# A change to a kernel

A Trainium2 kernel in Tile. Each change is traced through the code before it is run; then its result is given, and at the end why.

## The inputs

The reference program's inputs, by name, type and shape:

~~~text
L0_attn_x: float32 [2, 2048, 256]
L0_attn_Wq: float32 [3, 256, 256]
L0_attn_bq: float32 [3, 256]
L0_attn_Wk: float32 [3, 256, 256]
L0_attn_bk: float32 [3, 256]
L0_attn_Wv: float32 [3, 256, 256]
L0_attn_bv: float32 [3, 256]
L0_attn_Wo: float32 [3, 256, 256]
L0_attn_bo: float32 [3, 256]
L0_attn_omega: float32 [3, 16, 8]
L0_attn_ln1_g: float32 [3, 256]
L0_attn_ln1_b: float32 [3, 256]
L0_attn_ln2_g: float32 [3, 256]
L0_attn_ln2_b: float32 [3, 256]
L0_attn_W1: float32 [3, 256, 1024]
L0_attn_bf1: float32 [3, 1024]
L0_attn_W2: float32 [3, 1024, 256]
L0_attn_bf2: float32 [3, 256]
L0_ffn_wqkv: float32 [2, 256, 1536]
L0_ffn_q_scale: float32 [2, 64]
L0_ffn_k_scale: float32 [2, 64]
L0_ffn_wo: float32 [2, 512, 256]
L0_ffn_ln_g: float32 [2, 256]
L0_ffn_ln_b: float32 [2, 256]
L0_ffn_w1: float32 [2, 256, 1364]
L0_ffn_b1: float32 [2, 1364]
L0_ffn_w2: float32 [2, 682, 256]
L0_ffn_b2: float32 [2, 256]
L0_c: float32 [2, 256]
L0_wmod: float32 [256, 1536]
~~~

## The kernel

This version passes the check below. Parts that the changes do not touch are left out, as marked.

~~~python
from contextlib import ExitStack
import concourse.bass as bass
import concourse.tile as tile
from concourse import mybir
from concourse._compat import with_exitstack
F32 = mybir.dt.float32
AF = mybir.ActivationFunctionType
ALU = mybir.AluOpType
AX = mybir.AxisListType
PSUM = bass.MemoryType.PSUM
P = 128
KT = 2
TB = 512
NCH = TB // P
TA = 256
NCA = TA // P
EPS = 1e-5
C_ID, C_CAUS, C_MEAN, C_NH, C_HM, C_HM2, C_WIN, C_END = 0, 128, 256, 384, 512, 520, 536, 792
V_C = 0
V_A = 4
VA = {"bq": 0, "bk": 2, "bo": 4, "g1": 6, "b1": 8, "g2": 10, "b2": 12, "bf1": 14, "bf2": 22}
VA_N = 24
V_F = V_A + 3 * VA_N
# ... lines 24 to 30 stand in the diff
    x_in = t["x"]
    B, S, D = x_in.shape
    NB = S // TB
    LA = t["Wq"].shape[0]
    DFF = t["W1"].shape[2]
    NF = DFF // P
    LF = t["wqkv"].shape[0]
    INNER = t["wo"].shape[1]
    HID = t["w2"].shape[1]
    NH = 8
    const = ctx.enter_context(tc.tile_pool(name="const", bufs=1))
    xdram = ctx.enter_context(tc.tile_pool(name="xdram", bufs=1, space=bass.MemoryType.DRAM))
    cst = const.tile([P, C_END], F32, name="cst")
    nc.sync.dma_start(cst, t["consts"])
    vec = const.tile([P, V_END], F32, name="vec")
    nc.sync.dma_start(vec, t["vecs"])
    ident = cst[:, C_ID : C_ID + P]
    caus = cst[:, C_CAUS : C_CAUS + P]
    mean_w = cst[:, C_MEAN : C_MEAN + P]
# ... lines 50 to 52 left out
    win = cst[:, C_WIN : C_WIN + 256]
    eps_t = const.tile([P, 1], F32, name="eps_t")
    nc.gpsimd.memset(eps_t, EPS)
    mhalf = const.tile([P, 16], F32, name="mhalf")
    nc.gpsimd.memset(mhalf, -0.5)
    mod = const.tile([P, 6, KT, B], F32, name="mod")
    omt = const.tile([P, LA, 8, 2, 8], F32, name="omt")
    bvb = const.tile([P, LA, D], F32, name="bvb")
    nc.gpsimd.dma_start(bvb, t["bv"].partition_broadcast(P))
    R_G0, R_B0, R_GE, R_BE = 0, B, 2 * B, 3 * B
    R_G1 = 4 * B
    R_B1, R_G2, R_B2 = R_G1 + LA, R_G1 + 2 * LA, R_G1 + 3 * LA - 1
    NROW = R_G1 + 4 * LA - 2
    nc.scalar.preload_act_table_set("natural_log_exp_and_others")
    def by_readiness(chains):
        live, now = [[at, i, g] for i, (g, at) in enumerate(chains)], 0.0
        while live:
            e = min(live)
            step = next(e[2], None)
            if step is None:
                live.remove(e)
# ... lines 74 to 123 stand in the diff
            for b in range(B)
            for n in range(NB)
        }
    xmid = parked("x", [P, NCH, D])
    hmid = parked("h", [P, KT, TB])
    with ExitStack() as c1:
        wp = c1.enter_context(tc.tile_pool(name="wA", bufs=1))
        psum = c1.enter_context(tc.tile_pool(name="psA", bufs=1, space=PSUM))
        brow = wp.tile([P, NROW, D], F32, name="brow")
        def mm_tile(name):
            return psum.tile([P, TB], F32, tag="mm", name=name, bufs=2)
        with tc.tile_pool(name="pro", bufs=1) as pro:
            wmod = pro.tile([P, KT, 6 * D], F32, name="wmod")
            nc.scalar.dma_start(wmod, t["wmod"].rearrange("(k p) n -> p k n", p=P))
            om_rep = pro.tile([P, LA, 8], F32, name="om_rep")
            for h in range(8):
                nc.gpsimd.dma_start(om_rep[16 * h : 16 * h + 16], t["omega"].rearrange("l d m -> d l m"))
            W = {}
            for l in range(LA):
                for n, (name, kts, width) in enumerate(
                    (("Wq", KT, D), ("Wk", KT, D), ("Wv", KT, D), ("Wo", KT, D), ("W1", KT, DFF), ("W2", NF, D))
                ):
                    w = wp.tile([P, kts, width], F32, name=f"{name}{l}")
# ... lines 147 to 150 left out
            cv = vec[:, V_C : V_C + KT * B]
            sg = pro.tile([P, KT * B], F32, name="sg")
            nc.scalar.activation(sg, cv, AF.Exp, scale=-1.0)
            nc.vector.tensor_scalar(sg, sg, 1.0, None, ALU.add)
            nc.vector.reciprocal(sg, sg)
            nc.vector.tensor_tensor(sg, sg, cv, ALU.mult)
            pm = mm_tile("pm")
            for m in range(6 * KT):
                for kt in range(KT):
                    nc.tensor.matmul(
                        pm[:, m * B : (m + 1) * B],
                        wmod[:, kt, m * P : (m + 1) * P],
                        sg[:, kt * B : (kt + 1) * B],
# ... lines 164 to 166 left out
            nc.vector.tensor_copy(mod.rearrange("p a k b -> p (a k b)"), pm[:, : 6 * KT * B])
            for i in (1, 4):
                nc.vector.tensor_scalar(mod[:, i], mod[:, i], 1.0, None, ALU.add)
            for i in (2, 5):
                sgn = pro.tile([P, KT, B], F32, name=f"sgn{i}")
                nc.vector.tensor_scalar(sgn, mod[:, i], 0.0, 2.0, ALU.is_ge, ALU.mult)
                nc.vector.tensor_scalar(sgn, sgn, -1.0, None, ALU.add)
                neg = pro.tile([P, KT, B], F32, name=f"neg{i}")
                nc.vector.tensor_scalar(neg, mod[:, i], -1.0, None, ALU.mult)
                nc.vector.tensor_tensor(neg, neg, mod[:, i], ALU.max)
                nc.vector.tensor_scalar(neg, neg, 0.25, None, ALU.max)
                nc.vector.tensor_tensor(mod[:, i], sgn, neg, ALU.mult)
            cols = pro.tile([P, NROW, KT], F32, name="cols")
            def col(i, *parts):
                op = parts[2] if len(parts) > 2 else ALU.add
                if len(parts) == 1:
                    nc.vector.tensor_copy(cols[:, i, :], parts[0])
                else:
                    nc.vector.tensor_tensor(cols[:, i, :], parts[0], parts[1], op)
            def va(l, name):
                o = V_A + l * VA_N + VA[name]
                return vec[:, o : o + KT]
# ... lines 189 to 191 left out
            for l in range(LA - 1):
                col(R_G2 + l, va(l, "g2"))
                col(R_B2 + l, va(l, "b2"), va(l + 1, "bo"))
# ... lines 195 to 199 left out
            for i in range(0, NROW, 2):
# ... lines 201 to 207 left out
                tp = mm_tile("rowtp").rearrange("p (a c) -> p a c", c=P)
# ... lines 209 to 219 left out
        work = c1.enter_context(tc.tile_pool(name="workA", bufs=2))
        rp = c1.enter_context(tc.tile_pool(name="rA", bufs=2))
        fp = c1.enter_context(tc.tile_pool(name="featA", bufs=2))
        sp = c1.enter_context(tc.tile_pool(name="smallA", bufs=2))
        def normed(src):
# ... lines 225 to 229 left out
            rs = sp.tile([P, NCA], F32, tag="rs", name="rs")
# ... lines 231 to 238 left out
        def turned(dn, dst, gain, bias):
            tp = mm_tile("ntp").rearrange("p (k c) -> p k c", k=KT)
            for kt in range(KT):
                for c in range(NCA):
                    nc.tensor.transpose(
                        tp[:, kt, c * P : (c + 1) * P], dn[:, c, kt * P : (kt + 1) * P], ident
                    )
            for kt in range(KT):
                nc.scalar.activation(dst[:, kt, :], tp[:, kt, :], AF.Identity, bias=bias(kt), scale=gain(kt))
        def scaled(dn, gi, bi, plus=None):
            r = work.tile([P, NCA, D], F32, tag="res", name="res", bufs=5)
            add = brow[:, bi, :].unsqueeze(1).to_broadcast([P, NCA, D])
            if plus is not None:
                nc.gpsimd.tensor_tensor(plus, plus, add, ALU.add)
                add = plus
# ... lines 254 to 260 left out
        par = rp.tile([P, 2], F32, tag="par", name="par", bufs=1)
        nc.vector.tensor_reduce(par, hmask.rearrange("p (i q) -> p q i", q=2), AX.X, ALU.add)
        vpads = [
            rp.tile([P, NCA, 8, 4, 16], F32, tag=f"vp{i}", name=f"vp{i}", bufs=1) for i in range(2)
# ... lines 265 to 267 left out
        turn = [0]
        def favor_layer(b, n, l, h, hres):
            va = V_A + l * VA_N
            def v(name, i=0):
                return vec[:, va + VA[name] + i : va + VA[name] + i + 1]
            om = omt[:, l].rearrange("p h s m -> p (h s m)")
            xs, xq = {}, {}
            for wn, bn in (("Wq", "bq"), ("Wk", "bk")):
                pq = mm_tile("pq").rearrange("p (g c) -> p g c", g=KT)
# ... lines 277 to 344 left out
            def scores(c):
                cs = slice(c * P, (c + 1) * P)
                scs = [psum.tile([P, KT, 2, P], F32, tag="sc", name="sc", bufs=4) for _ in range(4)]
                for g in range(KT):
                    for i in range(4):
                        rs_ = slice(32 * i, 32 * i + 32)
# ... lines 351 to 376 left out
            sm = sp.tile([P, NCA, KT, P], F32, tag="sum", name="sum", bufs=1)
# ... lines 378 to 386 left out
            else:
                half = sp.tile([P, KT, P], F32, tag="stm", name="sth")
# ... lines 389 to 405 left out
            rr = sp.tile([P, NCA * KT, P], F32, tag="rr", name="rr", bufs=1)
# ... lines 407 to 412 left out
            for c in range(NCA):
                cs = slice(c * P, (c + 1) * P)
                st = states[c]
                for g in range(KT):
                    if st is not None:
                        nc.tensor.matmul(
                            nd[:, g, cs], st[:, g, :], qf[:, g, cs], start=True, stop=False,
                            skip_group_check=True,
                        )
                    for q in range(2):
                        for i in range(4):
                            nc.tensor.matmul(
# ... lines 425 to 429 left out
                                skip_group_check=True,
# ... lines 431 to 435 left out
            rt = mm_tile("rt").rearrange("p (g c) -> p g c", g=KT)
# ... lines 437 to 439 left out
            rb = fp.tile([P, KT, TA], F32, tag="rb", name="rb", bufs=1)
# ... lines 441 to 445 left out
            po = mm_tile("po").rearrange("p (c d) -> p c d", c=NCA)
            for c in range(NCA):
# ... lines 448 to 455 left out
                nc.vector.tensor_tensor(s[:, c, :], po[:, c, :], hres[:, c, :], ALU.add)
            dn = normed(s)
            yield 1.8, 4.5
            h1 = hp.tile([P, KT, TA], F32, tag="h1", name="h1", bufs=2)
            turned(dn, h1, lambda k: v("g1", k), lambda k: v("b1", k))
            hres = scaled(dn, R_G1 + l, R_B1 + l)
            yield 0.5, 1.3
            acc = psum.tile([P, NCA, D], F32, tag="acc", name="acc", bufs=1)
            fr = {}
            for f in range(NF + 1):
                if f < NF:
                    pf = psum.tile([P, TA], F32, tag="sc", name="pf", bufs=4)
# ... lines 468 to 476 left out
                    nc.scalar.activation(fr[f], pf, AF.Relu, bias=v("bf1", f))
                if f > 0:
                    for c in range(NCA):
                        nc.tensor.matmul(
                            acc[:, c, :],
# ... lines 482 to 485 left out
                            skip_group_check=True,
                        )
                if f == 0:
                    yield 0.9, 0.6
                elif f < NF:
                    yield 1.8, 0.0
            s = work.tile([P, NCA, D], F32, tag="s", name="s2")
            for c in range(NCA):
                nc.vector.tensor_tensor(s[:, c, :], acc[:, c, :], hres[:, c, :], ALU.add)
            dn = normed(s)
            yield 0.9, 4.5
# ... lines 497 to 499 left out
            turned(dn, h2, lambda k: v("g2", k), lambda k: v("b2", k))
            hres = scaled(dn, R_G2 + l, R_B2 + l)
            yield 0.5, 1.3
            return h2, hres
        def favor_stack(b):
            for n in range(S // TA):
                xin = work.tile([P, NCA, D], F32, tag="xin", name="xin")
# ... lines 507 to 510 left out
                yield 0.0, 5.0
                h = hp.tile([P, KT, TA], F32, tag="h", name="h0")
                turned(dn, h, lambda k: mod[:, 1, k, b : b + 1], lambda k: mod[:, 0, k, b : b + 1])
                hres = scaled(dn, R_G0 + b, R_B0 + b)
                yield 0.5, 1.3
                for l in range(LA):
                    h, hres = yield from favor_layer(b, n, l, h, hres)
                x1 = scaled(h, R_GE + b, R_BE + b, xin)
                at = n * NCA % NCH
                blk = b, n * TA // TB
                nc.sync.dma_start(xmid[blk][:, at : at + NCA, :], x1)
                dn = normed(x1)
                yield 0.0, 9.0
                hm = hp.tile([P, KT, TA], F32, tag="hm", name="hm", bufs=1)
                turned(dn, hm, lambda k: mod[:, 4, k, b : b + 1], lambda k: mod[:, 3, k, b : b + 1])
                nc.sync.dma_start(hmid[blk][:, :, at * P : at * P + TA], hm)
# ... lines 527 to 537 stand in the diff
            return psum.tile([P, TB], F32, tag="mm", name=name, bufs=2)
        def new_stream(b, n, before):
            s = strm.tile([P, 2 * TB + 1], F32, tag="s", name=f"s_{b}_{n}")
            if before is None:
                nc.gpsimd.memset(s[:, TB : TB + 1], 0.0)
            else:
                nc.gpsimd.tensor_copy(s[:, TB : TB + 1], before[:, 2 * TB : 2 * TB + 1])
# ... lines 545 to 843 stand in the diff
    "Wk": "L0_attn_Wk",
    "Wv": "L0_attn_Wv",
    "Wo": "L0_attn_Wo",
    "W1": "L0_attn_W1",
    "W2": "L0_attn_W2",
    "bv": "L0_attn_bv",
    "omega": "L0_attn_omega",
    "wmod": "L0_wmod",
    "wqkv": "L0_ffn_wqkv",
    "wo": "L0_ffn_wo",
    "w1": "L0_ffn_w1",
    "w2": "L0_ffn_w2",
    "q_scale": "L0_ffn_q_scale",
    "k_scale": "L0_ffn_k_scale",
}
def _consts():
# ... lines 860 to 872 left out
def _rope(S, dh=64, window=128):
    import numpy as np
    f = np.float32
    half = np.arange(0, dh, 2, dtype=f)
    inv = f(1.0) / np.power(f(10000.0), half / f(dh))
    pos = np.arange(S, dtype=f)
    fr = pos[:, None] * inv[None, :]
    fr = np.concatenate([fr, fr], -1)
    base = (half + f(0.4 * dh)) / f(1.4 * dh)
    power = (pos - f(S // 2)) / f(window // 2)
    scale = np.power(base[None, :], power[:, None])
    scale = np.concatenate([scale, scale], -1)
    sgn = np.where(np.arange(dh) < dh // 2, f(-1.0), f(1.0))
    out = []
    for v in (np.cos(fr), np.sin(fr) * sgn):
        qk = np.stack([v * scale * f(8.0), v / scale], 1).astype(f)
        out.append(np.ascontiguousarray(qk.reshape(S // P, P, 2, dh).transpose(1, 0, 2, 3)))
    return out
def _vecs(inp):
# ... lines 892 to 898 left out
    for kt in range(KT):
        for b in range(c.shape[0]):
            v[:, V_C + kt * c.shape[0] + b] = c[b, kt * P : (kt + 1) * P]
    names = {
        "bq": "bq", "bk": "bk", "bo": "bo", "g1": "ln1_g", "b1": "ln1_b",
        "g2": "ln2_g", "b2": "ln2_b", "bf1": "bf1", "bf2": "bf2",
    }
    for l in range(3):
        for n, src in names.items():
            put(V_A + l * VA_N + VA[n], inp["L0_attn_" + src][l])
    for l in range(2):
        o = V_F + l * VF_N
        put(o + VF["lg"], inp["L0_ffn_ln_g"][l])
        put(o + VF["lb"], inp["L0_ffn_ln_b"][l])
# ... lines 913 to 918 left out
def kernel(**inputs):
# ... lines 920 to 932 left out
    shape = inp["L0_attn_x"].shape
# ... lines 934 to 938 left out
~~~

## The check

Each version is built for the chip and then run in the instruction-level simulator with its race detector on. The run must end, and the outputs must be finite and agree with the reference within bounds. A version can fail by a data race, a semaphore race, a deadlock, NaN or inf, wrong values, a read of memory that it has not written, or a refusal by the build. The simulator fills memory that was never written with NaN and refuses most reads of bytes that still belong to an earlier tile. Tile gives a tile its slot at its first write; tiles of one tag take their slots in the order in which the code first writes them, while other ready work may be reordered; a deadlock over slots is found when the kernel is built. The race detector takes semaphore waits and drains, with what follows from them, as order. Queue order serves between TensorE's matmuls and transposes, except in the row-tile case below; on another engine it does not order a compute instruction's write after an earlier compute instruction's read, whatever the distance. It also counts as data races, when nothing orders them, two engines on one PSUM bank and 32-partition quadrant, reads included; two matmuls from different row tiles of one tiling mode into one bank and quadrant; and two Pool instructions in which different Q7 cores both read or both write the same 16 partitions, the cores being counted from each operand's start partition. A wait on an engine's compute instruction covers its earlier compute instructions. Most reads of SBUF or PSUM bytes last written under another tensor's name are refused, padding included.

## Change 1, to the kernel above

~~~diff
--- before.py
+++ after.py
@@ -24,7 +24,7 @@
 VF = {"lg": 0, "lb": 2, "b1a": 4, "b1g": 10, "b2": 16}
 VF_N = 18
 V_END = V_F + 2 * VF_N
-HID_CH = [114] * 5 + [112]
+HID_CH = [128] * 5 + [42]
 @with_exitstack
 def block_kernel(ctx: ExitStack, tc: tile.TileContext, t: dict, out: bass.AP):
     nc = tc.nc
@@ -74,50 +74,18 @@
                 continue
             now = max(now, e[0]) + step[0]
             e[0] = now + step[1]
-    def pipelined(chains, lag):
-        chains, live = iter(chains), []
-        while True:
-            if not live or (len(live) == 1 and live[0][1] >= lag):
-                g = next(chains, None)
-                if g is not None:
-                    live.append([g, 0])
-                elif not live:
-                    return
+    def woven(chains):
+        chains, live, newest = iter(chains), [], None
+        coming = next(chains, None)
+        while coming or live:
+            if coming and (newest is None or newest not in live or newest[1] >= coming[1]):
+                newest = [coming[0], 0]
+                live.append(newest)
+                coming = next(chains, None)
             for e in list(live):
                 e[1] += 1
                 if next(e[0], live) is live:
                     live.remove(e)
-    def staggered(chains, lag):
-        chains, live, turn = iter(chains), [], 0
-        while True:
-            if turn % lag == 0:
-                g = next(chains, None)
-                if g is not None:
-                    live.append(g)
-            if not live:
-                return
-            turn += 1
-            live = [g for g in live if next(g, live) is not live]
-    def layer_norm(src, dst, gain, bias, psum_tile, work, rpool):
-        n = src.shape[2]
-        def mean_of(v, name):
-            m = psum_tile(name)[:, :n]
-            for kt in range(KT):
-                nc.tensor.matmul(m, mean_w, v[:, kt, :], start=(kt == 0), stop=(kt == KT - 1))
-            return m
-        mean = mean_of(src, "mean")
-        d = work.tile([P, KT, n], F32, tag="w4", name="ln_d")
-        nc.vector.tensor_tensor(d, src, mean.unsqueeze(1).to_broadcast([P, KT, n]), ALU.subtract)
-        sq = work.tile([P, KT, n], F32, tag="w4", name="ln_sq")
-        nc.scalar.activation(sq, d, AF.Square)
-        yield
-        var = mean_of(sq, "var")
-        rs = rpool.tile([P, n], F32, tag="rs", name="ln_rs")
-        nc.scalar.activation(rs, var, AF.Ln, bias=eps_t)
-        nc.scalar.activation(rs, rs, AF.Exp, scale=-0.5)
-        nc.vector.tensor_tensor(d, d, rs.unsqueeze(1).to_broadcast([P, KT, n]), ALU.mult)
-        for kt in range(KT):
-            nc.vector.tensor_scalar(dst[kt], d[:, kt, :], gain(kt), bias(kt), ALU.mult, ALU.add)
     def parked(name, shape):
         return {
             (b, n): xdram.tile(shape, F32, tag=f"{name}{b}{n}", name=f"{name}{b}{n}")
@@ -527,11 +495,9 @@
                 yield 0.5, 0.0
         by_readiness([(favor_stack(0), 0.0), (favor_stack(1), 22.0)])
     with ExitStack() as c2:
-        strm = c2.enter_context(tc.tile_pool(name="strm", bufs=B * NB + 1))
-        hnp = c2.enter_context(tc.tile_pool(name="hn", bufs=2))
+        strm = c2.enter_context(tc.tile_pool(name="strm", bufs=2 * B * NB))
         wp = c2.enter_context(tc.tile_pool(name="wF", bufs=1))
         work = c2.enter_context(tc.tile_pool(name="workF", bufs=8))
-        rp = c2.enter_context(tc.tile_pool(name="rF", bufs=2))
         ap_ = c2.enter_context(tc.tile_pool(name="attF", bufs=2))
         psum = c2.enter_context(tc.tile_pool(name="psF", bufs=1, space=PSUM))
         def mm2(name):
@@ -545,299 +511,381 @@
             return s
         def rows(s):
             return [s[:, :TB], s[:, TB + 1 :]]
-        cur = {}
-        for n in range(NB):
-            for b in range(B):
-                s = new_stream(b, n, cur.get((b, n - 1)))
+        entry = {}
+        for b in range(B):
+            for n in range(NB):
+                s = new_stream(b, n, entry.get((b, n - 1)))
                 for kt in range(KT):
                     nc.sync.dma_start(rows(s)[kt], hmid[b, n][:, kt, :])
-                cur[b, n] = s
-        for l in range(LF):
-            vf = V_F + l * VF_N
-            def v(name, i=0, rows_=P, vf=vf):
-                return vec[:rows_, vf + VF[name] + i : vf + VF[name] + i + 1]
+                entry[b, n] = s
+        nt = S // P
+        NFH = len(HID_CH)
+        def load_attn(l):
             wqkv = wp.tile([P, KT, 3 * INNER], F32, tag="wqkv", name="wqkv")
             nc.sync.dma_start(wqkv, t["wqkv"][l].rearrange("(k p) n -> p k n", p=P))
-            wo = wp.tile([P, INNER // P, D], F32, tag="wo", name="wo")
-            nc.scalar.dma_start(wo, t["wo"][l].rearrange("(k p) n -> p k n", p=P))
-            rc = wp.tile([P, S // P, 2, 64], F32, tag="rc", name="rc")
+            rsn = wp.tile([P, nt, 2, 64], F32, tag="rsn", name="rsn")
+            nc.scalar.dma_start(rsn, t["rope_s"])
+            rc = wp.tile([P, nt, 2, 64], F32, tag="rc", name="rc")
             nc.sync.dma_start(rc, t["rope_c"])
-            rsn = wp.tile([P, S // P, 2, 64], F32, tag="rsn", name="rsn")
-            nc.scalar.dma_start(rsn, t["rope_s"])
             qks = wp.tile([P, 2, 64], F32, tag="qks", name="qks")
             nc.gpsimd.dma_start(qks[:, 0, :], t["q_scale"][l].partition_broadcast(P))
             nc.gpsimd.dma_start(qks[:, 1, :], t["k_scale"][l].partition_broadcast(P))
-            w1 = wp.tile([P, KT, 2 * HID], F32, tag="w1", name="w1")
-            nc.sync.dma_start(w1, t["w1"][l].rearrange("(k p) n -> p k n", p=P))
-            w2 = wp.tile([HID_CH[0], len(HID_CH), D], F32, tag="w2", name="w2")
-            nfull = HID_CH[0] * (len(HID_CH) - 1)
-            nc.scalar.dma_start(
-                w2[:, : len(HID_CH) - 1, :],
-                t["w2"][l, :nfull, :].rearrange("(k p) n -> p k n", p=HID_CH[0]),
-            )
-            nc.scalar.dma_start(w2[: HID_CH[-1], len(HID_CH) - 1, :], t["w2"][l, nfull:, :])
-            nt = S // P
-            nc.vector.tensor_tensor(rc, rc, qks.unsqueeze(1).to_broadcast([P, nt, 2, 64]), ALU.mult)
+            wo = wp.tile([P, INNER // P, D], F32, tag="wo", name="wo")
+            nc.scalar.dma_start(wo, t["wo"][l].rearrange("(k p) n -> p k n", p=P))
+            return wqkv, rc, rsn, qks, wo
+        def scale_tables(rc, rsn, qks):
             for hf in range(2):
-                nc.vector.tensor_tensor(
+                nc.gpsimd.tensor_tensor(
                     rsn[:, :, :, 32 * hf : 32 * hf + 32],
                     rsn[:, :, :, 32 * hf : 32 * hf + 32],
                     qks[:, :, 32 * (1 - hf) : 32 * (1 - hf) + 32].unsqueeze(1).to_broadcast([P, nt, 2, 32]),
                     ALU.mult,
                 )
-            keys, vals, mid = {}, {}, {}
-            def attn_tile(b, n, c):
-                s = cur[b, n]
-                ti = n * NCH + c
-                qk = work.tile([P, 2, NH, 64], F32, tag="w4", name="qk")
-                vt = ap_.tile([P, INNER], F32, tag="v", name="vt", bufs=5)
-                def project(i):
-                    pq = mm2("pqkv")
+            nc.vector.tensor_tensor(rc, rc, qks.unsqueeze(1).to_broadcast([P, nt, 2, 64]), ALU.mult)
+        AW, GW = HID_CH[0] * (NFH - 1), HID_CH[-1]
+        G_AT = 64
+        def load_mlp(l):
+            w1 = wp.tile([P, KT, 2 * AW + P], F32, tag="w1", name="w1")
+            src = t["w1"][l].rearrange("(k p) n -> p k n", p=P)
+            nc.gpsimd.memset(w1[:, :, 2 * AW + GW : 2 * AW + G_AT], 0.0)
+            for dst, at, w in (
+                (0, 0, AW), (AW, HID, AW), (2 * AW, AW, GW), (2 * AW + G_AT, HID + AW, GW)
+            ):
+                nc.sync.dma_start(w1[:, :, dst : dst + w], src[:, :, at : at + w])
+            w2 = wp.tile([P, NFH, D], F32, tag="w2", name="w2")
+            nc.scalar.dma_start(
+                w2[:, : NFH - 1, :], t["w2"][l, :AW, :].rearrange("(k p) n -> p k n", p=P)
+            )
+            nc.scalar.dma_start(w2[:GW, NFH - 1, :], t["w2"][l, AW:, :])
+            return w1, w2
+        win_r = wp.tile([P, 2 * P], F32, name="win_r")
+        for i in range(2):
+            nc.gpsimd.tensor_copy(win_r[:, i * P : (i + 1) * P], win[:, (1 - i) * P : (2 - i) * P])
+        attn_w = {0: load_attn(0)}
+        mlp_w = {0: load_mlp(0)}
+        scale_tables(*attn_w[0][1:4])
+        streams = [entry, {}]
+        mids = [{}, {}]
+        keys, vals = {}, {}
+        def v(l, name, i=0, rows_=P):
+            o = V_F + l * VF_N + VF[name] + i
+            return vec[:rows_, o : o + 1]
+        def attn_tile(l, b, n, c):
+            cur, mid = streams[l], mids[l]
+            wqkv, rc, rsn, _, wo = attn_w[l]
+            if l > 0 and (b, n, c) == (0, 1, 0):
+                mlp_w[l] = load_mlp(l)
+            s = cur[b, n]
+            ti = n * NCH + c
+            qk = work.tile([P, 2, NH, 64], F32, tag="w4", name="qk")
+            vt = ap_.tile([P, INNER], F32, tag="v", name="vt", bufs=5)
+            def project(i):
+                pq = mm2("pqkv")
+                for kt in range(KT):
+                    nc.tensor.matmul(
+                        pq,
+                        s[:, kt * TB + c * P : kt * TB + (c + 1) * P],
+                        wqkv[:, kt, i * INNER : (i + 1) * INNER],
+                        start=(kt == 0),
+                        stop=(kt == KT - 1),
+                    )
+                nc.scalar.copy(vt if i == 2 else qk[:, i].rearrange("p h d -> p (h d)"), pq)
+            project(0)
+            yield
+            project(1)
+            rot = work.tile([P, 2, NH, 64], F32, tag="w4", name="rot")
+            for hf in range(2):
+                lo, hi = 32 * hf, 32 * (1 - hf)
+                nc.gpsimd.tensor_tensor(
+                    rot[:, :, :, lo : lo + 32],
+                    qk[:, :, :, hi : hi + 32],
+                    rsn[:, ti, :, lo : lo + 32].unsqueeze(2).to_broadcast([P, 2, NH, 32]),
+                    ALU.mult,
+                )
+            sq = work.tile([P, 2 * NH, 64], F32, tag="w4", name="sq")
+            nc.scalar.activation(sq, qk.rearrange("p i h d -> p (i h) d"), AF.Square)
+            ss = ap_.tile([P, 2 * NH], F32, tag="ss", name="ss")
+            nc.vector.tensor_reduce(ss, sq, AX.X, ALU.add)
+            nc.vector.tensor_scalar(ss, ss, 1e-24, None, ALU.max)
+            nc.gpsimd.tensor_tensor(ss, ss, mhalf, ALU.pow)
+            yield
+            project(2)
+            nc.vector.tensor_tensor(
+                qk, qk, rc[:, ti].unsqueeze(2).to_broadcast([P, 2, NH, 64]), ALU.mult
+            )
+            nc.gpsimd.tensor_tensor(qk, qk, rot, ALU.add)
+            yield
+            qk3 = qk.rearrange("p i h d -> p (i h) d")
+            nc.vector.tensor_tensor(qk3, qk3, ss.unsqueeze(2).to_broadcast([P, 2 * NH, 64]), ALU.mult)
+            yield
+            yield
+            if ti == 0:
+                keys[l, b] = ap_.tile([P, NH // 2, 4, P], F32, tag="kT", name="kT", bufs=1)
+            kT = keys[l, b]
+            qT = ap_.tile([P, NH // 2, P], F32, tag="qT", name="qT")
+            for i in range(2):
+                tp = psum.tile([P, NH // 2, P], F32, tag="tr", name="tp", bufs=3)
+                flat = qk[:, i].rearrange("p h d -> p (h d)")
+                for pr in range(NH // 2):
+                    nc.tensor.transpose(tp[:, pr, :], flat[:, pr * P : (pr + 1) * P], ident)
+                if i == 0:
+                    nc.scalar.copy(qT, tp)
+                else:
+                    nc.vector.tensor_copy(kT[:, :, ti % 4, :], tp)
+            vals[l, b, ti] = vt
+            nj = 1 if ti == 0 else 2
+            kw = nj * P
+            at = ti % 4
+            if nj == 1:
+                around, slots, wm = [ti], slice(0, 1), win[:, P:]
+            elif at == 0:
+                around, slots, wm = [ti, ti - 1], slice(0, 4, 3), win_r
+            else:
+                around, slots, wm = [ti - 1, ti], slice(at - 1, at + 1), win
+            yield
+            mx = ap_.tile([P, NH], F32, tag="mx", name="mx")
+            sm = ap_.tile([P, NH], F32, tag="sum", name="sum")
+            probs = []
+            for hg in range(2):
+                pm = work.tile([P, 4, kw], F32, tag="w4", name="pm")
+                probs.append(pm)
+                sp_ = psum.tile([P, 2, TB], F32, tag="sim", name="sim", bufs=1)
+                for pp in range(2):
+                    pr = 2 * hg + pp
+                    for par in range(2):
+                        rs_ = slice(64 * par, 64 * par + 64)
+                        nc.tensor.matmul(
+                            sp_[:, par, pp * 256 : pp * 256 + kw],
+                            qT[rs_, pr, :],
+                            kT[rs_, pr, slots, :],
+                            start=True,
+                            stop=True,
+                        )
+                for pp in range(2):
+                    for par in range(2):
+                        hd = 4 * hg + 2 * pp + par
+                        nc.vector.tensor_tensor_reduce(
+                            pm[:, hd - 4 * hg, :],
+                            sp_[:, par, pp * 256 : pp * 256 + kw],
+                            wm,
+                            1.0,
+                            -3e38,
+                            ALU.add,
+                            ALU.max,
+                            mx[:, hd : hd + 1],
+                        )
+                h4 = slice(4 * hg, 4 * hg + 4)
+                nc.vector.tensor_scalar(mx[:, h4], mx[:, h4], -1.0, None, ALU.mult)
+                for hd in range(4 * hg, 4 * hg + 4):
+                    nc.scalar.activation(
+                        pm[:, hd - 4 * hg, :],
+                        pm[:, hd - 4 * hg, :],
+                        AF.Exp,
+                        bias=mx[:, hd : hd + 1],
+                        accum_out=sm[:, hd : hd + 1],
+                    )
+                yield
+            def turned(pr):
+                tp = psum.tile([P, 2, nj, P], F32, tag="tr", name="ptp", bufs=3)
+                for u in range(2):
+                    for j in range(nj):
+                        nc.tensor.transpose(
+                            tp[:, u, j, :],
+                            probs[pr // 2][:, 2 * (pr % 2) + u, j * P : (j + 1) * P],
+                            ident,
+                        )
+                pT = ap_.tile([P, 2, nj, P], F32, tag="pT", name="pT", bufs=4)
+                if pr % 2:
+                    nc.vector.tensor_copy(pT, tp)
+                else:
+                    nc.scalar.copy(pT, tp)
+                return pT
+            av = psum.tile([P, NH // 2, P], F32, tag="av", name="av", bufs=1)
+            def weigh(pr, pT):
+                for j in range(nj):
+                    for u in range(2):
+                        hd = 2 * pr + u
+                        nc.tensor.matmul(
+                            av[64 * u : 64 * u + 64, pr, :],
+                            vals[l, b, around[j]][:, hd * 64 : (hd + 1) * 64],
+                            pT[:, u, j, :],
+                            start=(j == 0),
+                            stop=(j == nj - 1),
+                            skip_group_check=True,
+                        )
+            pT = [turned(0), turned(1)]
+            yield
+            for pr in range(2):
+                weigh(pr, pT[pr])
+            pT = [turned(2), turned(3)]
+            nc.vector.reciprocal(sm, sm)
+            rr = ap_.tile([P, NH, 64], F32, tag="rr", name="rr", bufs=1)
+            nc.gpsimd.tensor_copy(rr, sm.unsqueeze(2).to_broadcast([P, NH, 64]))
+            yield
+            for pr in range(2, 4):
+                weigh(pr, pT[pr - 2])
+            rt = psum.tile([P, NH // 2, P], F32, tag="tr", name="rt", bufs=3)
+            for k in range(NH // 2):
+                nc.tensor.transpose(
+                    rt[:, k, :], rr[:, 2 * k : 2 * k + 2, :].rearrange("p h d -> p (h d)"), ident
+                )
+            rb = ap_.tile([P, NH // 2, P], F32, tag="rb", name="rb", bufs=1)
+            nc.scalar.copy(rb, rt)
+            oT = ap_.tile([P, NH // 2, P], F32, tag="oT", name="oT")
+            nc.vector.tensor_tensor(oT, av, rb, ALU.mult)
+            yield
+            yield
+            po = mm2("po2")[:, : KT * P].rearrange("p (m c) -> p m c", m=KT)
+            for m in range(KT):
+                for k in range(INNER // P):
+                    nc.tensor.matmul(
+                        po[:, m, :],
+                        wo[:, k, m * P : (m + 1) * P],
+                        oT[:, k, :],
+                        start=(k == 0),
+                        stop=(k == INNER // P - 1),
+                    )
+            if c == 0:
+                mid[b, n] = new_stream(b, n, mid.get((b, n - 1)))
+            y = mid[b, n]
+            cs = slice(c * P, (c + 1) * P)
+            for m in range(KT):
+                nc.vector.tensor_tensor(rows(y)[m][:, cs], po[:, m, :], rows(s)[m][:, cs], ALU.add)
+            yield
+            src = y[:, : 2 * TB].rearrange("p (k c) -> p k c", k=KT)[:, :, cs]
+            def mean_of(a, name):
+                both = ap_.tile([P, P], F32, tag="both", name="both")
+                nc.gpsimd.tensor_tensor(both, a[:, 0, :], a[:, 1, :], ALU.add)
+                m = mm2(name)[:, :P]
+                nc.tensor.matmul(m, mean_w, both, start=True, stop=True)
+                return m
+            mean = mean_of(src, "mean")
+            yield
+            d = ap_.tile([P, KT, P], F32, tag="ln_d", name="ln_d")
+            nc.vector.tensor_tensor(d, src, mean.unsqueeze(1).to_broadcast([P, KT, P]), ALU.subtract)
+            sq2 = ap_.tile([P, KT, P], F32, tag="ln_sq", name="ln_sq")
+            nc.scalar.activation(sq2, d, AF.Square)
+            yield
+            var = mean_of(sq2, "var")
+            yield
+            rs = ap_.tile([P, P], F32, tag="rs", name="ln_rs")
+            nc.scalar.activation(rs, var, AF.Ln, bias=eps_t)
+            nc.scalar.activation(rs, rs, AF.Exp, scale=-0.5)
+            nc.vector.tensor_tensor(d, d, rs.unsqueeze(1).to_broadcast([P, KT, P]), ALU.mult)
+            for kt in range(KT):
+                nc.scalar.activation(
+                    s[:, kt * TB + c * P : kt * TB + (c + 1) * P],
+                    d[:, kt, :],
+                    AF.Identity,
+                    bias=v(l, "lb", kt),
+                    scale=v(l, "lg", kt),
+                )
+        def finish_block(l, b, n, acc):
+            y = mids[l][b, n]
+            last = l == LF - 1
+            if not last:
+                nxt = streams[l + 1]
+                z = new_stream(b, n, nxt.get((b, n - 1)))
+                zr = rows(z)
+                nxt[b, n] = z
+            else:
+                z = work.tile([P, KT, TB], F32, tag="w4", name="z")
+                zr = [z[:, 0, :], z[:, 1, :]]
+            for m in range(KT):
+                nc.vector.scalar_tensor_tensor(
+                    zr[m], acc[:, m, :], v(l, "b2", m), rows(y)[m], ALU.add, ALU.add
+                )
+            if last:
+                xt = work.tile([P, NCH, D], F32, tag="w4", name="xl")
+                nc.sync.dma_start(xt, xmid[b, n])
+                for m in range(KT):
+                    nc.scalar.activation(zr[m], zr[m], AF.Identity, scale=mod[:, 5, m, b : b + 1])
+                return zr, xt
+        def write_block(b, n, zr, xt):
+            res = work.tile([P, NCH, D], F32, tag="w4", name="res")
+            for c2_ in range(NCH // 2):
+                tp = psum.tile([P, 2, D], F32, tag="tr", name="ztp", bufs=3)
+                for u in range(2):
+                    c = 2 * c2_ + u
+                    for m in range(KT):
+                        nc.tensor.transpose(
+                            tp[:, u, m * P : (m + 1) * P], zr[m][:, c * P : (c + 1) * P], ident
+                        )
+                half = slice(2 * c2_, 2 * c2_ + 2)
+                nc.vector.tensor_tensor(res[:, half, :], tp, xt[:, half, :], ALU.add)
+            nc.sync.dma_start(
+                out[b, n * TB : (n + 1) * TB, :].rearrange("(c p) d -> p c d", p=P), res
+            )
+        def mlp(l):
+            w1, w2 = mlp_w[l]
+            tiles = [(b, n, f) for b in range(B) for n in range(NB) for f in range(NFH)]
+            ge, ready = {}, None
+            for i, (b, n, f) in enumerate(tiles):
+                if l + 1 < LF and i == NFH:
+                    attn_w[l + 1] = load_attn(l + 1)
+                if l + 1 < LF and i == 3 * NFH:
+                    scale_tables(*attn_w[l + 1][1:4])
+                hb, w = streams[l][b, n], HID_CH[f]
+                pg = psum.tile([P, TB], F32, tag="tr", name="pg", bufs=3)
+                if f < NFH - 1:
+                    pa = mm2("pa")
+                    parts = ((pg, AW + f * P), (pa, f * P))
+                    gate = pg
+                else:
+                    pa = pg
+                    parts = ((pg, 2 * AW),)
+                    gate = pg[G_AT : G_AT + w, :]
+                for pt, off in parts:
                     for kt in range(KT):
                         nc.tensor.matmul(
-                            pq,
-                            s[:, kt * TB + c * P : kt * TB + (c + 1) * P],
-                            wqkv[:, kt, i * INNER : (i + 1) * INNER],
+                            pt,
+                            w1[:, kt, off : off + P],
+                            hb[:, kt * TB : (kt + 1) * TB],
                             start=(kt == 0),
                             stop=(kt == KT - 1),
                         )
-                    nc.scalar.copy(vt if i == 2 else qk[:, i].rearrange("p h d -> p (h d)"), pq)
-                project(0)
+                ge[i] = ap_.tile([P, TB], F32, tag="pT", name="ge", bufs=4)
+                nc.scalar.activation(ge[i][:w, :], gate, AF.Gelu, bias=v(l, "b1g", f, w))
+                nc.vector.scalar_tensor_tensor(
+                    ge[i][:w, :], pa[:w, :], v(l, "b1a", f, w), ge[i][:w, :], ALU.add, ALU.mult
+                )
+                if ready:
+                    write_block(*ready)
+                    ready = None
+                if i > 0:
+                    ready = second(l, i - 1, tiles[i - 1], ge.pop(i - 1), w2)
                 yield
-                project(1)
-                rot = work.tile([P, 2, NH, 64], F32, tag="w4", name="rot")
-                for hf in range(2):
-                    lo, hi = 32 * hf, 32 * (1 - hf)
-                    nc.gpsimd.tensor_tensor(
-                        rot[:, :, :, lo : lo + 32],
-                        qk[:, :, :, hi : hi + 32],
-                        rsn[:, ti, :, lo : lo + 32].unsqueeze(2).to_broadcast([P, 2, NH, 32]),
-                        ALU.mult,
-                    )
-                sq = work.tile([P, 2 * NH, 64], F32, tag="w4", name="sq")
-                nc.scalar.activation(sq, qk.rearrange("p i h d -> p (i h) d"), AF.Square)
-                ss = ap_.tile([P, 2 * NH], F32, tag="ss", name="ss")
-                nc.vector.tensor_reduce(ss, sq, AX.X, ALU.add)
-                nc.vector.tensor_scalar(ss, ss, 1e-24, None, ALU.max)
-                nc.gpsimd.tensor_tensor(ss, ss, mhalf, ALU.pow)
+            ready = second(l, len(tiles) - 1, tiles[-1], ge.pop(len(tiles) - 1), w2)
+            if ready:
                 yield
-                project(2)
-                nc.vector.tensor_tensor(
-                    qk, qk, rc[:, ti].unsqueeze(2).to_broadcast([P, 2, NH, 64]), ALU.mult
-                )
-                nc.gpsimd.tensor_tensor(qk, qk, rot, ALU.add)
-                yield
-                qk3 = qk.rearrange("p i h d -> p (i h) d")
-                nc.vector.tensor_tensor(qk3, qk3, ss.unsqueeze(2).to_broadcast([P, 2 * NH, 64]), ALU.mult)
-                yield
-                yield
-                if ti == 0:
-                    keys[b] = ap_.tile([P, NH // 2, S], F32, tag="kT", name="kT", bufs=1)
-                kT = keys[b]
-                qT = ap_.tile([P, NH // 2, P], F32, tag="qT", name="qT")
-                for i in range(2):
-                    tp = psum.tile([P, NH // 2, P], F32, tag="tr", name="tp", bufs=3)
-                    flat = qk[:, i].rearrange("p h d -> p (h d)")
-                    for pr in range(NH // 2):
-                        nc.tensor.transpose(tp[:, pr, :], flat[:, pr * P : (pr + 1) * P], ident)
-                    if i == 0:
-                        nc.scalar.copy(qT, tp)
-                    else:
-                        nc.vector.tensor_copy(kT[:, :, ti * P : (ti + 1) * P], tp)
-                vals[b, ti] = vt
-                nj = 1 if ti == 0 else 2
-                kw = nj * P
-                k0 = (ti + 1 - nj) * P
-                wm = win[:, 256 - kw :]
-                yield
-                mx = ap_.tile([P, NH], F32, tag="mx", name="mx")
-                sm = ap_.tile([P, NH], F32, tag="sum", name="sum")
-                probs = []
-                for hg in range(2):
-                    pm = work.tile([P, 4, kw], F32, tag="w4", name="pm")
-                    probs.append(pm)
-                    sp_ = psum.tile([P, 2, TB], F32, tag="sim", name="sim", bufs=1)
-                    for pp in range(2):
-                        pr = 2 * hg + pp
-                        for par in range(2):
-                            rs_ = slice(64 * par, 64 * par + 64)
-                            nc.tensor.matmul(
-                                sp_[:, par, pp * 256 : pp * 256 + kw],
-                                qT[rs_, pr, :],
-                                kT[rs_, pr, k0 : k0 + kw],
-                                start=True,
-                                stop=True,
-                            )
-                    for pp in range(2):
-                        for par in range(2):
-                            hd = 4 * hg + 2 * pp + par
-                            nc.vector.tensor_tensor_reduce(
-                                pm[:, hd - 4 * hg, :],
-                                sp_[:, par, pp * 256 : pp * 256 + kw],
-                                wm,
-                                1.0,
-                                -3e38,
-                                ALU.add,
-                                ALU.max,
-                                mx[:, hd : hd + 1],
-                            )
-                    h4 = slice(4 * hg, 4 * hg + 4)
-                    nc.vector.tensor_scalar(mx[:, h4], mx[:, h4], -1.0, None, ALU.mult)
-                    for hd in range(4 * hg, 4 * hg + 4):
-                        nc.scalar.activation(
-                            pm[:, hd - 4 * hg, :],
-                            pm[:, hd - 4 * hg, :],
-                            AF.Exp,
-                            bias=mx[:, hd : hd + 1],
-                            accum_out=sm[:, hd : hd + 1],
-                        )
-                    yield
-                def turned(pr):
-                    tp = psum.tile([P, 2, nj, P], F32, tag="tr", name="ptp", bufs=3)
-                    for u in range(2):
-                        for j in range(nj):
-                            nc.tensor.transpose(
-                                tp[:, u, j, :],
-                                probs[pr // 2][:, 2 * (pr % 2) + u, j * P : (j + 1) * P],
-                                ident,
-                            )
-                    pT = ap_.tile([P, 2, nj, P], F32, tag="pT", name="pT", bufs=4)
-                    if pr % 2:
-                        nc.vector.tensor_copy(pT, tp)
-                    else:
-                        nc.scalar.copy(pT, tp)
-                    return pT
-                av = psum.tile([P, NH // 2, P], F32, tag="av", name="av", bufs=1)
-                def weigh(pr, pT):
-                    for j in range(nj):
-                        for u in range(2):
-                            hd = 2 * pr + u
-                            nc.tensor.matmul(
-                                av[64 * u : 64 * u + 64, pr, :],
-                                vals[b, ti + 1 - nj + j][:, hd * 64 : (hd + 1) * 64],
-                                pT[:, u, j, :],
-                                start=(j == 0),
-                                stop=(j == nj - 1),
-                                skip_group_check=True,
-                            )
-                pT = [turned(0), turned(1)]
-                yield
-                for pr in range(2):
-                    weigh(pr, pT[pr])
-                pT = [turned(2), turned(3)]
-                nc.vector.reciprocal(sm, sm)
-                rr = ap_.tile([P, NH, 64], F32, tag="rr", name="rr", bufs=1)
-                nc.gpsimd.tensor_copy(rr, sm.unsqueeze(2).to_broadcast([P, NH, 64]))
-                yield
-                for pr in range(2, 4):
-                    weigh(pr, pT[pr - 2])
-                rt = psum.tile([P, NH // 2, P], F32, tag="tr", name="rt", bufs=3)
-                for k in range(NH // 2):
-                    nc.tensor.transpose(
-                        rt[:, k, :], rr[:, 2 * k : 2 * k + 2, :].rearrange("p h d -> p (h d)"), ident
-                    )
-                rb = ap_.tile([P, NH // 2, P], F32, tag="rb", name="rb", bufs=1)
-                nc.scalar.copy(rb, rt)
-                oT = ap_.tile([P, NH // 2, P], F32, tag="oT", name="oT")
-                nc.vector.tensor_tensor(oT, av, rb, ALU.mult)
-                yield
-                yield
-                po = mm2("po2")[:, : KT * P].rearrange("p (m c) -> p m c", m=KT)
-                for m in range(KT):
-                    for k in range(INNER // P):
-                        nc.tensor.matmul(
-                            po[:, m, :],
-                            wo[:, k, m * P : (m + 1) * P],
-                            oT[:, k, :],
-                            start=(k == 0),
-                            stop=(k == INNER // P - 1),
-                        )
-                if c == 0:
-                    mid[b, n] = new_stream(b, n, mid.get((b, n - 1)))
-                y = mid[b, n]
-                cs = slice(c * P, (c + 1) * P)
-                for m in range(KT):
-                    nc.vector.tensor_tensor(rows(y)[m][:, cs], po[:, m, :], rows(s)[m][:, cs], ALU.add)
-            staggered([attn_tile(b, n, c) for b in range(B) for n in range(NB) for c in range(NCH)], 4)
-            nxt = {}
-            def mlp_block(b, n):
-                y = mid[b, n]
-                hb = hnp.tile([P, KT, TB], F32, tag="hn", name="hn")
-                yield from layer_norm(
-                    y[:, : 2 * TB].rearrange("p (k c) -> p k c", k=KT),
-                    [hb[:, 0, :], hb[:, 1, :]],
-                    lambda k: v("lg", k),
-                    lambda k: v("lb", k),
-                    mm2,
-                    work,
-                    rp,
-                )
-                yield
-                acc = psum.tile([P, KT, TB], F32, tag="sim", name="acc", bufs=1)
-                ge = {}
-                for f in range(len(HID_CH) + 1):
-                    if f < len(HID_CH):
-                        w, o = HID_CH[f], f * HID_CH[0]
-                        pg = psum.tile([P, TB], F32, tag="tr", name="pg", bufs=3)
-                        pa = mm2("pa")
-                        for pt, off in ((pg, HID + o), (pa, o)):
-                            for kt in range(KT):
-                                nc.tensor.matmul(
-                                    pt[:w, :],
-                                    w1[:, kt, off : off + w],
-                                    hb[:, kt, :],
-                                    start=(kt == 0),
-                                    stop=(kt == KT - 1),
-                                )
-                        ge[f] = ap_.tile([HID_CH[0], TB], F32, tag="pT", name="ge", bufs=4)
-                        nc.scalar.activation(ge[f][:w, :], pg[:w, :], AF.Gelu, bias=v("b1g", f, w))
-                        nc.vector.scalar_tensor_tensor(
-                            ge[f][:w, :], pa[:w, :], v("b1a", f, w), ge[f][:w, :], ALU.add, ALU.mult
-                        )
-                    if f > 0:
-                        w = HID_CH[f - 1]
-                        for m in range(KT):
-                            nc.tensor.matmul(
-                                acc[:, m, :],
-                                w2[:w, f - 1, m * P : (m + 1) * P],
-                                ge[f - 1][:w, :],
-                                start=(f == 1),
-                                stop=(f == len(HID_CH)),
-                            )
-                    yield
-                last = l == LF - 1
-                if not last:
-                    z = new_stream(b, n, nxt.get((b, n - 1)))
-                    zr = rows(z)
-                else:
-                    z = work.tile([P, KT, TB], F32, tag="w4", name="z")
-                    zr = [z[:, 0, :], z[:, 1, :]]
-                for m in range(KT):
-                    nc.vector.scalar_tensor_tensor(
-                        zr[m], acc[:, m, :], v("b2", m), rows(y)[m], ALU.add, ALU.add
-                    )
-                nxt[b, n] = z
-                if last:
-                    xt = work.tile([P, NCH, D], F32, tag="w4", name="xl")
-                    nc.sync.dma_start(xt, xmid[b, n])
-                    for m in range(KT):
-                        nc.scalar.activation(zr[m], zr[m], AF.Identity, scale=mod[:, 5, m, b : b + 1])
-                    res = work.tile([P, NCH, D], F32, tag="w4", name="res")
-                    for c2_ in range(NCH // 2):
-                        tp = psum.tile([P, 2, D], F32, tag="tr", name="ztp", bufs=3)
-                        for u in range(2):
-                            c = 2 * c2_ + u
-                            for m in range(KT):
-                                nc.tensor.transpose(
-                                    tp[:, u, m * P : (m + 1) * P], zr[m][:, c * P : (c + 1) * P], ident
-                                )
-                        half = slice(2 * c2_, 2 * c2_ + 2)
-                        nc.vector.tensor_tensor(res[:, half, :], tp, xt[:, half, :], ALU.add)
-                    nc.sync.dma_start(
-                        out[b, n * TB : (n + 1) * TB, :].rearrange("(c p) d -> p c d", p=P), res
-                    )
-            pipelined([mlp_block(b, n) for b in range(B) for n in range(NB)], 6)
-            cur = nxt
+                write_block(*ready)
+        accs = [None]
+        def second(l, i, tile_, g, w2):
+            b, n, f = tile_
+            w = HID_CH[f]
+            if f == 0:
+                accs[0] = psum.tile([P, KT, TB], F32, tag="sim", name="acc", bufs=1)
+            acc = accs[0]
+            for m in range(KT):
+                nc.tensor.matmul(
+                    acc[:, m, :],
+                    w2[:w, f, m * P : (m + 1) * P],
+                    g[:w, :],
+                    start=(f == 0),
+                    stop=(f == NFH - 1),
+                )
+            if f == NFH - 1:
+                done = finish_block(l, b, n, acc)
+                return done and (b, n, *done)
+        chains = []
+        for l in range(LF):
+            for b in range(B):
+                for n in range(NB):
+                    for c in range(NCH):
+                        first = l > 0 and (b, n, c) == (0, 0, 0)
+                        chains.append((attn_tile(l, b, n, c), 46 if first else 4))
+            chains.append((mlp(l), 11))
+        woven(chains)
 _PLAIN = {
     "x": "L0_attn_x",
     "Wq": "L0_attn_Wq",
~~~

### Trace

1. The diff, hunk by hunk.
- `HID_CH` becomes `[128] * 5 + [42]`, which changes the chunk widths of the MLP.
- `pipelined`, `staggered` and `layer_norm` go, and `woven(chains)` comes.
- Pools: `strm` goes to `2 * B * NB` buffers; `hn` and `rF` are removed.
- `load_attn` and `scale_tables` cover tags `wqkv`, `rsn`, `rc`, `qks`, `wo`.
- `load_mlp` gives `w1` the shape `[P, KT, 2 * AW + P]`, with a packed last chunk, and `w2` the shape `[P, NFH, D]`.
- `win_r` is a new tile, and `kT` becomes a ring of four slots.
- The layer norm moves into `attn_tile`, writes `s` in place and adds tags `both`, `ln_d`, `ln_sq`.
- `mlp`, `second`, `finish_block` and `write_block` form one chain per layer, on PSUM tags `tr`, `mm`, `sim`.

2. Chunk arithmetic. The old sum is 114·5 + 112 = 682, and the new one is 128·5 + 42 = 682, so `HID` is still covered. `AW` = 640, `GW` = 42, `NFH` = 6, `V_F` is unchanged. The lines that fill the bias vectors in `_vecs` are left out, so their new chunk layout stays unseen.

3. PSUM. `mm` takes 2 banks, `tr` 3, `sim` 2 (one tile of 4 KiB) and `av` 1. That is 8 banks, and it fits.

4. `woven`. A chain starts once the newest one has advanced by the lag of the coming chain. Can the MLP's hold on `sim` shut out the last attention tile's scores? In `attn_tile`, segment 6 transposes, 7 and 8 write `sim`, 9 to 11 write `tr`, 13 writes `po2`, and 17 writes the normed columns. `chains.append((mlp(l), 11))` makes the MLP start in the round where the last attention tile runs segment 12. Its first `acc` is written a round later, after that tile's `sim` and `tr` uses. The remaining segments only take `mm`, and `pa` there depends on nothing that this tile still has to write for the first block. No cycle over slots appears.

5. Weight reloads. `load_attn(l + 1)` comes at `i == NFH`, the seventh MLP segment, when the last attention tile would be at segment 18. That tile has only 17 segments, so its reads of `wo`, `rc` and `wqkv` all precede the reload in the code. `mlp_w[l] = load_mlp(l)` is called at tile (0, 1, 0) of layer 1, four tiles after a start lagged by 46 segments. The layer-0 MLP has B·NB·6 tiles, so with B = 2 and NB = 4 its 48 tiles end before that point. With a shorter MLP, `newest not in live` releases the next chain.

6. Does the in-place layer norm destroy columns that are still needed? The second row starts at `TB + 1`, while projections and normed writes use `TB + c * P`. Tile c writes TB + 128c to TB + 128c + 127. Tile c + 1 projects from TB + 128(c + 1), which is untouched. Its residual starts one column later. Column `2 * TB`, read by `new_stream`, is never overwritten, since tile 3 ends at 2·TB − 1. The layer norm's first shifted column for tile c > 0 comes from tile c − 1 at segment 13, and for c = 0 from `new_stream`. Tile tracks these dependencies, and the values agree.

7. The ring. For ti = 4, `at` = 0, `slice(0, 4, 3)` gives slots 0 and 3, that is, tiles 4 and 3. `around` = [4, 3] and `win_r` holds the halves of `win` swapped, so keys, mask and values agree. For ti = 5, slots 0 and 1 hold tiles 4 and 5 with plain `win`. Slot reuse comes four tiles later, long after its reads in the code.

8. The stream slots. Four entries per batch and four mids at NB = 4 make 16 tiles for 16 slots. The next layer's `z` for (0, 0) follows the oldest entry, whose last reads are the projections of MLP chunk 5, already issued when `finish_block` runs. It is free of a cycle.

9. `w1`, column by column. `2 * AW + P` = 1280 + 128 = 1408. The writes are:
- the DMA to 0, width 640: columns 0 to 639;
- the DMA to 640, width 640: columns 640 to 1279;
- the DMA to 1280, width 42: columns 1280 to 1321;
- the DMA to 2·640 + 64 = 1344, width 42: columns 1344 to 1385;
- `nc.gpsimd.memset(w1[:, :, 2 * AW + GW : 2 * AW + G_AT], 0.0)`: columns 1322 to 1343.

Who writes columns 1386 to 1407? Nothing in `load_mlp` does, and `w1` is local to it and otherwise only read through `mlp_w`. The zeroed gap lies between the two halves; the tail of 22 columns is left out.

10. Is the tail read? In `mlp`, chunks f = 0 to 4 use offsets 640 + 128f and 128f, up to column 1279. At f = 5, `parts = ((pg, 2 * AW),)`, and the matmul takes `w1[:, kt, off : off + P]`, columns 1280 to 1407, for both `kt`. It therefore loads columns 1386 to 1407 on all 128 partitions. Those become output partitions 106 to 127 of `pg`.

11. Does it matter that the results are discarded? `gate = pg[G_AT : G_AT + w, :]` takes partitions 64 to 105, and `pa[:w, :]` takes 0 to 41. The Trainium skill's TensorE page says a matmul computes `lhsT.T @ rhs`, so a stationary column reaches only its own output partition, and the useful values stay right. The read itself is still made. The `wF` pool opens after `c1` closed the phase-A pools, so these bytes either belonged to an earlier tile or were never written. The check refuses the first; the second is a read of unwritten memory.

12. Operand legality of the packed chunk. The activation reads PSUM at partition 64 and writes SBUF at 0, over 42 partitions, and `scalar_tensor_tensor` has one PSUM tensor and one SBUF tensor, both at partition 0. The Trainium skill's PSUM page allows one PSUM tensor input per VectorE instruction. `win_r` is written by two copies before use. The Pool operands in `mean_of`, `win_r` and `scale_tables` all lie in SBUF.

13. Weighing. No build refusal or slot cycle was found, and the ordering is left to tracked tiles. The certain fault is the unwritten tail of `w1`: at the sixth tile of the first MLP, the matmul with offset 1280 reads columns 1386 to 1407, on every schedule. The forecast is a refused read of memory this tile never wrote.

Verdict before the run: it reads memory that it has not written, or goes out of bounds (chance of passing: 4 in 100).

### Result

The version read memory that it had not written, or went out of bounds.

~~~text
RuntimeError: Attempt to read data for sbuf tensor w1_14427 (id: 2579) accessed memory that's potentially conflicting with
  - xin_12574 (line 474, id: 2244)
~~~

## Trying a fix

Steps 9 to 11 found this fault: the message's `w1_14427` is the `w1` tile whose columns 1386 to 1407 nobody writes, and `xin_12574` is the earlier tile still owning such bytes. A repair must give the tail this tile's own write, in every `load_mlp`.

~~~diff
--- before.py
+++ after.py
@@ -549,4 +549,5 @@
             src = t["w1"][l].rearrange("(k p) n -> p k n", p=P)
             nc.gpsimd.memset(w1[:, :, 2 * AW + GW : 2 * AW + G_AT], 0.0)
+            nc.gpsimd.memset(w1[:, :, 2 * AW + G_AT + GW :], 0.0)
             for dst, at, w in (
                 (0, 0, AW), (AW, HID, AW), (2 * AW, AW, GW), (2 * AW + G_AT, HID + AW, GW)
~~~

The second memset covers columns 1386 to 1407 for both `kt`, so with the gap and the four DMAs all 1408 columns are written, without overlap, in each layer. It adds no space and one Pool write at the same start partition as the first. The remaining risk is a fault that the refused read hid: the left-out bias layout in `_vecs`, a race in the woven chains, or a slot cycle at the layer-1 reload. Chance of passing: 87 in 100.

The patched version passed the check.

The run confirms that the added memset closes the refused read; the patched version was not run on a chip. The patch cures the fault, since every column that the packed matmul loads is now written, and it gives up no part of the change. "A repair must give the tail this tile's own write" is too strong: a matmul of the first 106 columns into 106 partitions of `pg` would leave the tail unread. The slot cycle did not belong among the faults that the refused read could hide: a deadlock over slots is found when the kernel is built, and the failing version had got past the build to the read. The price is one more Pool memset per `load_mlp`.

## Why change 1 failed

The deciding rule is the check's: most reads of SBUF or PSUM bytes last written under another tensor's name are refused, this matmul's read of `w1` among them, whether or not the result is used. Before the change one DMA filled all `2 * HID` columns of `w1`, and each matmul took only `off : off + w`. On a chip the useful values would be unharmed (not run): by `lhsT.T @ rhs`, as in step 11, a stale column reaches only its own output partition, and the code reads none of 106 to 127.

The trace in hindsight. Steps 9 and 10 decided it, by listing each write into `w1` against the 128 columns that the packed chunk loads; their counts hold on recount. Step 11 left two cases open, an earlier tile's bytes or never-written ones; the message settles the first. Step 2 left the omitted lines of `_vecs` open; steps 5 and 8 took NB as 4, which `NB = S // TB` gives for S = 2048. The failing version was built, which already rules out a slot cycle; the bias layout and the order of the reloads it leaves open. The patched version keeps those lines and passed, which shows no fault there. No run showed a second fault.

To carry over. When chunks are packed into one weight tile with a zeroed gap, list the columns written by each DMA and memset and compare them with the widest matmul slice, including the tail past the last half, even where the output rows are discarded.
